# A change to a kernel

A Trainium2 kernel in raw Bass. Each change is traced through the code before it is run; then its result is given, and at the end why.

## The inputs

From the reference program:

~~~python
kernel_name = 'mk_macaron_d1_jaxref_r2_6da5e8'
~~~

The reference program's inputs, by name, type and shape:

~~~text
L0_attn_x: float32 [8, 1024, 512]
L0_attn_Wq: float32 [512, 512]
L0_attn_bq: float32 [512]
L0_attn_Wk: float32 [512, 512]
L0_attn_bk: float32 [512]
L0_attn_Wv: float32 [512, 512]
L0_attn_bv: float32 [512]
L0_attn_Wo: float32 [512, 512]
L0_attn_bo: float32 [512]
L0_ffn_w_router: float32 [512, 32]
L0_ffn_w_gate: float32 [32, 512, 512]
L0_ffn_w_up: float32 [32, 512, 512]
L0_ffn_w_down: float32 [32, 512, 512]
~~~

## The kernel

This version passes the check below. Parts that the changes do not touch are left out, as marked.

~~~python
import concourse.bass as bass
from concourse import mybir
from contextlib import ExitStack
F32 = mybir.dt.float32
F32R = mybir.dt.float32r
BF16 = mybir.dt.bfloat16
I32 = mybir.dt.int32
U32 = mybir.dt.uint32
ALU = mybir.AluOpType
ACT = mybir.ActivationFunctionType
AX = mybir.AxisListType
P = 128
B, L, D = 8, 1024, 512
T = B * L
# ... lines 15 to 23 stand in the diff
KF = F // P
TJ = 4
GROUP = TJ * P
NG = T // GROUP
EPS = 1e-5
BANK = 512
def past(count):
    return max(count, 0) if isinstance(count, int) else count
def work_out(eng, *counts):
    for count in counts:
        if not isinstance(count, int):
            eng.compute_val(count)
def rounds(eng, n, body):
    assert n % 2 == 0 and n >= 4
    body(0, 0)
    body(0, 1)
    if n > 4:
        with eng.Fori(1, n // 2 - 1) as i:
            body(i, 0)
            body(i, 1)
    body(n // 2 - 1, 0)
    body(n // 2 - 1, 1)
def after_first(i, par):
    return not isinstance(i, int) or 2 * i + par > 0
def rounds_ahead(eng, n, body):
    def pair(i, more=True):
        body(i, 0, (i, 1), (i + 1, 0) if more else None)
        body(i, 1, (i + 1, 0) if more else None, (i + 1, 1) if more else None)
# ... lines 52 to 55 left out
def rounds_deep(eng, n, body):
    def pair(i, left=2):
        rs = [(i + k // 2, k % 2) if k // 2 <= left else None for k in range(6)]
        body(i, 0, rs[0:5])
        body(i, 1, rs[1:6])
# ... lines 61 to 65 left out
def rounds_by(depth, eng, n, body):
    assert n % depth == 0 and n >= 2 * depth
    for b in range(depth):
        body(0, b, depth)
    with eng.Fori(1, n // depth - 1) as i:
        for b in range(depth):
            body(i, b, depth)
    for b in range(depth):
        body(n // depth - 1, b, depth - 1 - b)
def rounds_out(depth, n, body):
    assert n % depth == 0
    for p in range(n):
        body(p // depth, p % depth, min(n - 1 - p, depth))
class Chain:
    def __init__(self, sem, steps):
        self.sem, self.steps = sem, steps
# ... lines 82 to 89 left out
class Space:
    def __init__(self, nc, name):
        self.nc, self.name, self.ctx, self.sems = nc, name, ExitStack(), []
    def sb(self, name, shape, dt=F32):
        return self.ctx.enter_context(self.nc.sbuf_tensor(f"{self.name}_{name}", shape, dt))
    def ps(self, name, shape, dt=F32):
        return self.ctx.enter_context(self.nc.psum_tensor(f"{self.name}_{name}", shape, dt))
    def bank(self, name, n):
        return self.ps(name, [P, BANK])[:, 0:n]
    def sem(self, name):
        self.sems.append(self.ctx.enter_context(self.nc.semaphore(f"{self.name}_{name}")))
        return self.sems[-1]
    def pair(self, make, name, *a):
        return [make(f"{name}_{i}", *a) for i in range(2)]
    def clear(self):
        nums = sorted(s.num for s in self.sems)
        lo = nums[0]
        for a, b in zip(nums, nums[1:] + [None]):
            if b != a + 1:
                self.nc.all_engine_barrier(sems_to_clear=range(lo, a + 1))
                lo = b
# ... lines 111 to 113 left out
def matmul3(nc, out, lhs, rhs, start, stop):
    nc.tensor.matmul(out, lhs[0], rhs[0], start=start, stop=False)
    nc.tensor.matmul(out, lhs[0], rhs[1], start=False, stop=False)
    return nc.tensor.matmul(out, lhs[1], rhs[0], start=False, stop=stop)
def tiles(ap):
    return ap.rearrange("(j p) n -> p j n", p=P)
def route(nc, name, moved, x_in, wr, cst, base_out, table, attn=None):
    S = Space(nc, name)
    sb, ps, sem = S.sb, S.ps, S.sem
    with S.ctx:
        ident = sb("ident", [P, P])
# ... lines 125 to 127 left out
        iota = sb("iota", [P, E])
        tokf = sb("tokf", [P, TJ])
        wr_sb = sb("wr", [P, KD, E])
        unset = sb("unset", [P, NOSLOT // P, META], I32)
        eps = sb("eps", [P, 1])
        run = sb("run", [P, E], BF16)
        x = S.pair(sb, "x", [P, TJ, D])
        xn = S.pair(sb, "xn", [P, TJ, D])
        base = S.pair(sb, "base", [P, TJ, D])
# ... lines 137 to 147 left out
        shifted = sb("shifted", [P, TJ, E])
        ex = sb("ex", [P, TJ, E])
# ... lines 150 to 161 left out
        tp = S.pair(ps, "tp", [P, KD, P])
        logits = S.bank("logits", TJ * E).rearrange("p (j e) -> p j e", e=E)
        posp = S.bank("posp", TJ * E).rearrange("p (j e) -> p j e", e=E)
        s_const = sem("s_const")
# ... lines 166 to 179 left out
        s_tp = sem("s_tp")
# ... lines 181 to 216 left out
        met = (s_const, 16 * n_const)
# ... lines 218 to 223 left out
        def _(sp):
            if attn:
                sp.dma_start(sums[:, :], sums_in).then_inc(s_sums, 16)
            sp.dma_start(ident[:, :], cst["ident"]).then_inc(s_const, 16)
            sp.dma_start(trif[:, :], cst["tri"]).then_inc(s_const, 16)
            sp.dma_start(iota[:, :], cst["iota"]).then_inc(s_const, 16)
            sp.dma_start(tokf[:, :], cst["tok"]).then_inc(s_const, 16)
            sp.dma_start(wr_sb[:, :, :], wr.rearrange("(k p) e -> p k e", p=P)).then_inc(s_const, 16)
            if attn:
                sp.dma_start(bo_sb[:, :], bo.rearrange("(o n) -> o n", o=1).broadcast_to([P, D])).then_inc(s_const, 16)
                sp.dma_start(wraw[:, :, :], woT.rearrange("(k p) n -> p k n", p=P)).then_inc(s_const, 16)
# ... lines 235 to 237 left out
            def load(i, par):
                sp.wait_ge(s_xn, past(TJ * (2 * i + par - 1)))
                sp.wait_ge(s_base, past(TJ * (2 * i + par - 1)))
                sp.dma_start(x[par][:, :, :], x_ap(x_in, i, par)).then_inc(s_x[par], 16)
            def load_ao(i, par):
                sp.wait_ge(s_ao_lo, past(2 * i + par - 1))
# ... lines 244 to 253 left out
            def step(i, par, ahead):
# ... lines 255 to 284 left out
        def _(pool):
# ... lines 286 to 299 left out
            def scatter(r, par):
# ... lines 301 to 303 left out
                for j in range(TJ):
                    nc.gpsimd.indirect_dma_start(
                        out=table[0:NOSLOT, :], out_offset=bass.IndirectOffsetOnAxis(ap=slot_i[par][:, j:j + 1], axis=0),
                        in_=pay[par][:, j, :], in_offset=None,
                        bounds_check=NOSLOT - 1, oob_is_err=False).then_inc(s_scat[par], 16)
            def step(i, par, ahead):
# ... lines 310 to 325 left out
        def _(act):
# ... lines 327 to 353 left out
            def step(i, par, ahead):
# ... lines 355 to 378 left out
        def _(dve):
# ... lines 380 to 382 left out
            dve.wait_ge(s_const, 16 * n_const)
            dve.wait_ge(s_memset, 5)
            nc.vector.tensor_copy(tri[:, :], trif[:, :]).then_inc(s_setup, 1)
            if attn:
                nc.vector.tensor_copy(wo[0][:, :, :], wraw[:, :, :]).then_inc(s_wo, 1)
                dve.wait_ge(s_wo, 1)
                nc.vector.tensor_tensor(out=wo[1][:, :, :], in0=wraw[:, :, :], in1=wo[0][:, :, :].bitcast(F32),
                                        op=ALU.subtract).then_inc(s_wo, 1)
            def bias(i, par):
                dve.wait_ge(s_x[par], 16 * (i + 1))
                nc.vector.tensor_tensor(out=x[par][:, :, :], in0=x[par][:, :, :],
                                        in1=bo_sb[:, :].unsqueeze(1).broadcast_to([P, TJ, D]),
                                        op=ALU.add).then_inc(s_xb, 1)
            def measure(i, par, js):
# ... lines 397 to 400 left out
                for j in js:
                    n = TJ * r + j
                    if attn:
                        dve.wait_ge(s_op, n + 1)
                        nc.vector.tensor_tensor(out=x[par][:, j, :], in0=x[par][:, j, :], in1=op[j][:, :],
                                                op=ALU.add).then_inc(s_x2, 1)
                        dve.wait_ge(s_x2, n + 1)
                    dve.wait_ge(s_mv, past(n - 1))
                    nc.vector.bn_stats(stats[j % 2][:, :], x[par][:, j, :]).then_inc(s_stats, 1)
                    work_out(dve, n + 1, r, TJ * r)
                    dve.wait_ge(*met)
# ... lines 412 to 415 left out
            def normalise(i, par):
                r = 2 * i + par
                dve.wait_ge(s_std, r + 1)
                dve.wait_ge(s_mv, TJ * (r + 1))
                nc.vector.reciprocal(rstd[:, :], std[:, :]).then_inc(s_rstd, 1)
                nc.vector.tensor_scalar(stdh[:, :], std[:, :], 0.5, None, ALU.add).then_inc(s_stdh, 1)
                dve.wait_ge(s_rstd, r + 1)
                dve.wait_ge(s_tp, past(TJ * r - TJ))
                for j in range(TJ):
                    nc.vector.tensor_scalar(xn[par][:, j, :], x[par][:, j, :], mv[:, j, 0:1], rstd[:, j:j + 1],
                                            ALU.subtract, ALU.mult).then_inc(s_xn, 1)
                dve.wait_ge(s_stdh, r + 1)
                dve.wait_ge(s_base, past(TJ * (r - 1)))
                nc.vector.tensor_scalar(grow[par][:, :], rstd[:, :], 0.5, 1.0, ALU.mult, ALU.add).then_inc(s_lin, 1)
                nc.vector.scalar_tensor_tensor(shift[par][:, :], mv[:, :, 0], -0.5, rstd[:, :],
                                               ALU.mult, ALU.mult).then_inc(s_lin, 1)
                nc.vector.tensor_copy(hold[par][:, :, 0], mv[:, :, 0]).then_inc(s_hold, 1)
                nc.vector.reciprocal(hold[par][:, :, 1], stdh[:, :]).then_inc(s_hold, 1)
            def choose(i, par):
                r = 2 * i + par
                work_out(dve, TJ * (r + 1))
                dve.wait_ge(*met)
# ... lines 438 to 441 left out
                dve.wait_ge(*met)
# ... lines 443 to 445 left out
                nc.vector.tensor_tensor(out=shifted[:, :, :], in0=logits[:, :, :],
                                        in1=top[:, :, 0:1].broadcast_to([P, TJ, E]),
                                        op=ALU.subtract).then_inc(s_shifted, 1)
# ... lines 449 to 453 left out
                nc.vector.tensor_tensor(out=onehot[:, :, :], in0=iota[:, :].unsqueeze(1).broadcast_to([P, TJ, E]),
                                        in1=idxf[:, :].unsqueeze(2).broadcast_to([P, TJ, E]),
                                        op=ALU.is_equal).then_inc(s_onehot, 1)
            def gates(i, par):
                r = 2 * i + par
                dve.wait_ge(s_exp, r + 1)
                pick.link(nc.vector.tensor_reduce(out=den[:, :], in_=ex[:, :, :], axis=AX.X, op=ALU.add))
                pick.link(nc.vector.reciprocal(gate[:, :], den[:, :]))
                dve.wait_ge(s_onehot, r + 1)
                pick.link(nc.vector.tensor_reduce(out=seen[:, :], in_=onehot[:, :, :].rearrange("p j e -> p e j"),
                                                  axis=AX.X, op=ALU.add))
            def slots(i, par):
                r = 2 * i + par
                dve.wait_ge(s_pos, r + 1)
                nc.vector.tensor_tensor(out=run[:, :], in0=run[:, :], in1=seen[:, :], op=ALU.add).then_inc(s_run, 1)
                place.start(dve, r)
                place.link(nc.vector.tensor_tensor(out=picked[:, :, :], in0=posp[:, :, :], in1=onehot[:, :, :],
                                                   op=ALU.mult))
                place.link(nc.vector.tensor_reduce(out=pos[:, :], in_=picked[:, :, :], axis=AX.X, op=ALU.add))
                place.link(nc.vector.tensor_scalar(ok[:, :], pos[:, :], float(C), None, ALU.is_le))
                place.link(nc.vector.scalar_tensor_tensor(slot[:, :], idxf[:, :], float(CP), pos[:, :],
                                                          ALU.mult, ALU.add))
                place.link(nc.vector.scalar_tensor_tensor(slot2[:, :], slot[:, :], -1.0 - NOSLOT, ok[:, :],
                                                          ALU.add, ALU.mult))
                dve.wait_ge(s_scat[par], 16 * TJ * i)
                dve.wait_ge(s_hold, 2 * (r + 1))
                place.link(nc.vector.tensor_scalar(slot_i[par][:, :], slot2[:, :], float(NOSLOT), None, ALU.add))
                place.link(nc.vector.tensor_copy(pay[par][:, :, 0], tokf[:, :]))
                place.link(nc.vector.tensor_scalar(tokf[:, :], tokf[:, :], float(GROUP), None, ALU.add))
                place.link(nc.vector.tensor_copy(pay[par][:, :, 2:4].bitcast(F32), hold[par][:, :, :]))
                nc.vector.scalar_tensor_tensor(pay[par][:, :, 1].bitcast(F32), gate[:, :], 0.5, ok[:, :],
                                               ALU.mult, ALU.mult).then_inc(s_slots, 1)
                work_out(dve, r + 1, r + 1)
                dve.wait_ge(*met)
                dve.wait_ge(s_slots, r + 1)
                dve.wait_ge(s_run, r + 1)
            def step(i, par, ahead):
                if attn and ahead[1]:
                    normalise(*ahead[1])
# ... lines 493 to 501 left out
                else:
# ... lines 503 to 508 left out
                    if ahead[2]:
                        normalise(*ahead[2])
            for par in range(2):
# ... lines 512 to 514 left out
                if not attn or par == 0:
                    normalise(0, par)
            rounds_deep(dve, NG, step)
        @block.tensor
        def _(pe):
            pe.wait_ge(s_const, 16 * n_const)
# ... lines 521 to 524 left out
            def project(i, par, j):
# ... lines 526 to 528 left out
                pe.wait_ge(s_x2, past(n - TJ + 1))
                for k in range(KD):
                    last = matmul3(nc, op[j][:, :], [a[:, k, j * P:(j + 1) * P] for a in ao[par]],
                                   [w[:, k, :] for w in wo], k == 0, k == KD - 1)
                last.then_inc(s_op, 1)
            def turn(i, par, j):
                n = TJ * (2 * i + par) + j
                pe.wait_ge(s_xn, n + 1)
                pe.wait_ge(s_xnT, past(n - 1))
                for k in range(KD):
                    last = nc.tensor.transpose(tp[j % 2][:, k, :], xn[par][:, j, k * P:(k + 1) * P], ident[:, :])
                last.then_inc(s_tp, 1)
            def products(i, par, j):
# ... lines 542 to 545 left out
                for k in range(KD):
                    last = nc.tensor.matmul(logits[:, j, :], xnT[j % 2][:, k, :], wr_sb[:, k, :],
                                            start=k == 0, stop=k == KD - 1)
                last.then_inc(s_logits, 1)
            def positions(i, par):
# ... lines 551 to 554 left out
                for j in range(TJ):
                    nc.tensor.matmul(posp[:, j, :], tri[:, :], onehot[:, j, :], start=True, stop=False)
                    for before in range(j):
                        nc.tensor.matmul(posp[:, j, :], ones[:, :], onehot[:, before, :], start=False, stop=False)
                    last = nc.tensor.matmul(posp[:, j, :], ones[:, :], run[:, :], start=False, stop=True)
                last.then_inc(s_pos, 1)
            def step(i, par, ahead):
                for j in range(TJ + 1):
                    if attn and ahead[2] and j < TJ:
                        project(*ahead[2], j)
                    if ahead[1] and j < TJ:
                        turn(*ahead[1], j)
                    if j == (1 if attn else 0):
                        positions(i, par)
                    if ahead[1] and j > 0:
                        products(*ahead[1], j - 1)
            if attn:
                for par in range(2):
                    for j in range(TJ):
                        project(0, par, j)
            for j in range(TJ + 1):
                if j < TJ:
                    turn(0, 0, j)
                if j > 0:
                    products(0, 0, j - 1)
            rounds_deep(pe, NG, step)
def experts(nc, name, moved, rows, table, wg, wu, wd, cst):
# ... lines 582 to 608 stand in the diff
        s_xh = sem("s_xh")
        s_xl = sem("s_xl")
        s_gu = sem("s_gu")
        s_sg = sem("s_sg")
        s_af = sem("s_af")
        s_ah = sem("s_ah")
        s_al = sem("s_al")
# ... lines 616 to 623 stand in the diff
            return DEPTH * i + b
        def turns(i, b):
# ... lines 626 to 687 stand in the diff
            e, par = number(i, b), b % 2
            act.wait_ge(s_raw[w][par], 16 * (turns(i, b) + 1))
            act.wait_ge(s_gu, past(KF * (e - 1)))
            act.wait_ge(s_y, past(CT * (e - 1)))
            nc.scalar.activation(split[w][par][0][:, :, :], raw[w][par][:, :, :], ACT.Copy).then_inc(s_hi, 1)
        def lo_weight(dve, w, i, b):
            e, par = number(i, b), b % 2
            dve.wait_ge(s_hi, 3 * e + w + 1)
            nc.vector.tensor_tensor(out=split[w][par][1][:, :, :], in0=raw[w][par][:, :, :],
# ... lines 697 to 707 stand in the diff
                for f in range(KF):
                    n = KF * e + f
                    act.wait_ge(s_gu, n + 1)
                    act.wait_ge(s_af, past(n - 1))
                    nc.scalar.activation(sg[f % 2][:, :], gp[f % 2][:, :], ACT.Silu).then_inc(s_sg, 1)
# ... lines 713 to 746 stand in the diff
                for f in range(KF):
# ... lines 748 to 805 stand in the diff
                n = CT * e + c
                if c == 0:
                    pe.wait_ge(s_lo, 3 * e + 3)
                pe.wait_ge(s_yc, past(n - 1))
                for f in range(KF):
# ... lines 811 to 834 stand in the diff
    NB = 4
    NQ = 2 * KD
    NU = NQ // 2
    HALF = HD // 2
    with S.ctx:
        ident = sb("ident", [P, P])
        eps = sb("eps", [P, 1])
        cos = sb("cos", [P, L])
        sin = sb("sin", [P, L])
        w = [S.pair(sb, f"w{m}", [P, KD, D], F32R) for m in range(3)]
        wraw = [sb(f"wraw{m}", [P, KD, D]) for m in range(3)]
        bqk = [sb(f"b{m}", [P, KD]) for m in range(2)]
        bv = sb("bv", [P, D])
        x = S.pair(sb, "x", [P, TJ, D])
        xa = sb("xa", [P, TJ, D])
        stats = S.pair(sb, "stats", [P, 6])
        mv = sb("mv", [P, TJ, 2])
        std = sb("std", [P, TJ])
        rstd = sb("rstd", [P, TJ])
        xT = [S.pair(sb, f"xT{par}", [P, KD, GROUP], F32R) for par in range(2)]
        ac = S.pair(sb, "ac", [P, GROUP])
        as_ = S.pair(sb, "as", [P, GROUP])
        bc = S.pair(sb, "bc", [P, GROUP])
        bs = S.pair(sb, "bs", [P, GROUP])
        qh = [sb(f"qh{t}", [P, GROUP], F32R) for t in range(NB)]
        ql = [sb(f"ql{t}", [P, GROUP], F32R) for t in range(NB)]
        v = [sb(f"v{j}", [P, NH, HD]) for j in range(TJ)]
        tp = S.pair(ps, "tp", [P, KD, P])
        pp = [ps(f"pp{t}", [P, GROUP]) for t in range(NB)]
        vp = S.pair(ps, "vp", [P, D])
        s_ident = sem("s_ident")
        s_const = sem("s_const")
# ... lines 867 to 876 left out
        s_tp = sem("s_tp")
        s_xh = sem("s_xh")
        s_xl = sem("s_xl")
# ... lines 880 to 889 left out
        met = (s_ident, 16)
        N_CONST = 5
        ORDER = (0, 2, 1)
        def rows(ap, i, par):
            return tiles(ap[bass.ds((2 * i + par) * GROUP, GROUP), :])
        @block.sync
        def _(sp):
            def load(i, par):
                sp.wait_ge(s_xa, past(TJ * (2 * i + par - 1)))
                sp.dma_start(x[par][:, :, :], rows(x_in, i, par)).then_inc(s_x[par], 16)
            def store_q(i, par, t):
                sp.wait_ge(s_ql, NQ * (2 * i + par) + t + 1)
                out = (q_out, k_out)[t // KD]
                g, side = t % KD // 2, t % 2
                for part, s in ((0, qh), (1, ql)):
                    rows_of = out[part, bass.ds(i, 1), g * 2 * P:(g + 1) * 2 * P, par * GROUP:(par + 1) * GROUP].rearrange(
                        "o (h e d) q -> e (o h) d q", e=2, d=HALF)
                    sp.dma_start(rows_of[side], s[t % NB][:, :].bitcast(F32)).then_inc(s_q_stored[t % NB], 16)
            def store_v(i, par, j):
                sp.wait_ge(s_v, TJ * (2 * i + par) + j + 1)
                sp.dma_start(v_out[bass.ds(i, 1), :, par * GROUP + j * P:par * GROUP + (j + 1) * P, :].rearrange(
# ... lines 911 to 913 left out
            sp.dma_start(ident[:, :], cst["ident"]).then_inc(s_ident, 16)
            for m in ORDER:
                sp.dma_start(wraw[m][:, :, :], wT[m].rearrange("(k p) n -> p k n", p=P)).then_inc(s_wraw[m], 16)
            for m in range(2):
                sp.dma_start(bqk[m][:, :], bias[m]).then_inc(s_const, 16)
            for dst, src in ((cos, cst["cos"]), (sin, cst["sin"])):
                sp.dma_start(dst[:, :], src).then_inc(s_const, 16)
            sp.dma_start(bv[:, :], bias[2].rearrange("(o n) -> o n", o=1).broadcast_to([P, D])).then_inc(s_const, 16)
            load(0, 1)
            def step(i, par, nxt, far):
# ... lines 924 to 932 left out
            rounds_ahead(sp, NG, step)
            sp.wait_ge(s_const, 16 * N_CONST)
# ... lines 935 to 939 left out
        def _(pool):
            nc.gpsimd.memset(eps[:, :], EPS).then_inc(s_memset, 1)
            def turn(i, par, u):
                n = NU * (2 * i + par) + u
                pool.wait_ge(s_mul, 4 * n + 3)
                nc.gpsimd.tensor_tensor(out=ac[u % 2][:, :], in0=ac[u % 2][:, :], in1=bs[u % 2][:, :],
                                        op=ALU.subtract).then_inc(s_rot, 1)
                pool.wait_ge(s_mul, 4 * n + 4)
                nc.gpsimd.tensor_tensor(out=bc[u % 2][:, :], in0=bc[u % 2][:, :], in1=as_[u % 2][:, :],
                                        op=ALU.add).then_inc(s_rot, 1)
            def lo_q(i, par, t):
# ... lines 951 to 954 left out
                nc.gpsimd.tensor_tensor(out=ql[t % NB][:, :], in0=q[:, :], in1=qh[t % NB][:, :].bitcast(F32),
                                        op=ALU.subtract).then_inc(s_ql, 1)
            def step(i, par, nxt, far):
                for u in range(NU):
                    turn(i, par, u)
# ... lines 960 to 963 left out
        def _(act):
# ... lines 965 to 969 left out
            def hi_w(m):
                act.wait_ge(s_wraw[m], 16)
                nc.scalar.activation(w[m][0][:, :, :], wraw[m][:, :, :], ACT.Copy).then_inc(s_wh, 1)
            def hi_x(i, par, j):
                n = TJ * (2 * i + par) + j
                act.wait_ge(s_tp, n + 1)
                act.wait_ge(s_vp, past(TJ * (2 * i + par - 1)))
                nc.scalar.activation(xT[par][0][:, :, j * P:(j + 1) * P], tp[j % 2][:, :, :],
                                     ACT.Copy).then_inc(s_xh, 1)
            def hi_q(i, par, t):
# ... lines 980 to 983 left out
                nc.scalar.activation(qh[t % NB][:, :], q[:, :], ACT.Copy).then_inc(s_qh, 1)
            def step(i, par, nxt, far):
# ... lines 986 to 1001 left out
        def _(dve):
            dve.wait_ge(s_ident, 16)
            dve.wait_ge(s_memset, 1)
            def lo_w(m):
                dve.wait_ge(s_wh, ORDER.index(m) + 1)
                nc.vector.tensor_tensor(out=w[m][1][:, :, :], in0=wraw[m][:, :, :], in1=w[m][0][:, :, :].bitcast(F32),
                                        op=ALU.subtract).then_inc(s_w, 1)
            def measure(i, par, js):
                r = 2 * i + par
                dve.wait_ge(s_x[par], 16 * (i + 1))
                for j in js:
                    dve.wait_ge(s_mv, past(TJ * r + j - 1))
                    nc.vector.bn_stats(stats[j % 2][:, :], x[par][:, j, :]).then_inc(s_stats, 1)
                for j in js:
                    work_out(dve, TJ * r + j + 1, r, TJ * r)
                    dve.wait_ge(*met)
# ... lines 1018 to 1021 left out
            def normalise(i, par):
                r = 2 * i + par
                dve.wait_ge(s_std, r + 1)
                dve.wait_ge(s_mv, TJ * (r + 1))
                nc.vector.reciprocal(rstd[:, :], std[:, :]).then_inc(s_rstd, 1)
                dve.wait_ge(s_rstd, r + 1)
                dve.wait_ge(s_tp, TJ * r)
                for j in range(TJ):
                    nc.vector.tensor_scalar(xa[:, j, :], x[par][:, j, :], mv[:, j, 0:1], rstd[:, j:j + 1],
                                            ALU.subtract, ALU.mult).then_inc(s_xa, 1)
            def lo_x(i, par, j):
                n = TJ * (2 * i + par) + j
                dve.wait_ge(s_xh, n + 1)
                nc.vector.tensor_tensor(out=xT[par][1][:, :, j * P:(j + 1) * P], in0=tp[j % 2][:, :, :],
                                        in1=xT[par][0][:, :, j * P:(j + 1) * P].bitcast(F32),
                                        op=ALU.subtract).then_inc(s_xl, 1)
            def multiply(i, par, t):
# ... lines 1039 to 1042 left out
                if t % 2 == 0:
                    dve.wait_ge(s_ql, past(n - 2))
                for out, table in ((ac, cos), (as_, sin)) if t % 2 == 0 else ((bs, sin), (bc, cos)):
                    nc.vector.scalar_tensor_tensor(out[u % 2][:, :], pp[t % NB][:, :],
                                                   bqk[t // KD][:, t % KD:t % KD + 1], table[:, pos],
                                                   ALU.add, ALU.mult).then_inc(s_mul, 1)
            def copy_v(i, par, j):
# ... lines 1050 to 1052 left out
                nc.vector.tensor_tensor(out=v[j][:, :, :],
                                        in0=vp[j % 2][:, :].rearrange("p (h d) -> p h d", h=NH),
                                        in1=bv[:, :].rearrange("p (h d) -> p h d", h=NH), op=ALU.add).then_inc(s_v, 1)
            def step(i, par, nxt, far):
# ... lines 1057 to 1082 left out
        def _(pe):
            pe.wait_ge(s_ident, 16)
            def turn(i, par, j):
                n = TJ * (2 * i + par) + j
                pe.wait_ge(s_xa, n + 1)
                pe.wait_ge(s_xl, past(n - 1))
                for k in range(KD):
                    last = nc.tensor.transpose(tp[j % 2][:, k, :], xa[:, j, k * P:(k + 1) * P], ident[:, :])
                last.then_inc(s_tp, 1)
            def project(i, par, t):
# ... lines 1093 to 1097 left out
                for k in range(KD):
                    last = matmul3(nc, pp[t % NB][:, :], [s[:, k, c * P:(c + 1) * P] for s in w[m]],
                                   [s[:, k, :] for s in xT[par]], k == 0, k == KD - 1)
                last.then_inc(s_pp, 1)
            def values(i, par, j):
# ... lines 1103 to 1106 left out
                for k in range(KD):
                    last = matmul3(nc, vp[j % 2][:, :], [s[:, k, j * P:(j + 1) * P] for s in xT[par]],
                                   [s[:, k, :] for s in w[2]], k == 0, k == KD - 1)
                last.then_inc(s_vp, 1)
            def step(i, par, nxt, far):
# ... lines 1112 to 1122 left out
def attention(nc, name, q_in, k_in, v_in, cst, ao_out, sum_out):
    S = Space(nc, name)
    sb, ps, sem = S.sb, S.ps, S.sem
    NP = B * NH // 2
    KT = L // P
    HALF = L // 2
# ... lines 1129 to 1131 left out
    DEPTH = 4
    RING = 4
# ... lines 1134 to 1137 left out
    with S.ctx:
        ident = sb("ident", [P, P])
# ... lines 1140 to 1154 left out
        s_const = sem("s_const")
# ... lines 1156 to 1177 left out
        def ahead(i, b, k):
            return i + (b + k) // DEPTH, (b + k) % DEPTH
        @block.sync
        def _(sp):
            sp.dma_start(ident[:, :], cst["ident"]).then_inc(s_const, 16)
            def load(i, b):
# ... lines 1184 to 1192 left out
                for c in range(2):
                    rows = slice(2 * c * HD, 2 * (c + 1) * HD)
# ... lines 1195 to 1210 left out
            def step(i, b, left):
# ... lines 1212 to 1223 left out
        def _(pool):
# ... lines 1225 to 1230 left out
            def add(p, g, h):
# ... lines 1232 to 1235 left out
            def step(i, b, left):
# ... lines 1237 to 1241 left out
        def _(act):
# ... lines 1243 to 1262 left out
            def step(i, b, left):
                p = DEPTH * i + b
                last = None
                if i + b > 0:
                    k = DEPTH // 2 * i + b // 2 if b % 2 else DEPTH // 2 * i + b // 2 - 1
                    last = p - 1, (b + 1) % 2, k
# ... lines 1269 to 1283 left out
        def _(dve):
            dve.wait_ge(s_const, 16)
            dve.wait_ge(s_memset, 3 + DEPTH)
            def maxima(i, b, qt):
# ... lines 1288 to 1291 left out
                nc.vector.tensor_reduce(out=big[b % 2][:, :, qt, 0], in_=mx[:, :, :, :].rearrange("p h c k -> p h (c k)"),
                                        axis=AX.X, op=ALU.max).then_inc(s_max, 1)
# ... lines 1294 to 1297 left out
            def step(i, b, left):
# ... lines 1299 to 1313 left out
        def _(pe):
            pe.wait_ge(s_const, 16)
            pe.wait_ge(s_memset, 3 + DEPTH)
            def rough(i, b, qt):
# ... lines 1318 to 1321 left out
                for c in range(2):
                    for h in range(2):
                        rows = slice((2 * c + h) * HD, (2 * c + h + 1) * HD)
                        last = nc.tensor.matmul(mx[:, h, c, :], mq[b][rows, qt * P:(qt + 1) * P], mk[b][rows, :],
                                                start=True, stop=True)
                last.then_inc(s_mx, 1)
            def row(i, b):
# ... lines 1329 to 1331 left out
                for t in range(KT // 2):
                    for h in range(2):
                        for c in range(2):
                            last = nc.tensor.matmul(zp[tile(h, c), t * P:(t + 1) * P], big[b % 2][:, h, c * (KT // 2) + t, :],
# ... lines 1336 to 1344 left out
            def products(p, b, kt):
# ... lines 1346 to 1348 left out
                for h in range(2):
                    for c in range(2):
                        last = nc.tensor.matmul(op[tile(h, c), :], v[b][:, kt, h, :], pr[h][kt % RING][:, half(c)],
                                                start=kt == 0, stop=kt == KT - 1)
                last.then_inc(s_v, 1)
            def totals(p, g, left):
# ... lines 1355 to 1359 left out
                for h in range(2):
                    for c in range(2):
                        last = nc.tensor.matmul(zp[tile(h, c), :], ones[:, :], pairsum[h][g % 2][:, half(c)],
                                                start=g == 0, stop=g == NG2 - 1)
                last.then_inc(s_z, 1)
            def step(i, b, left):
                p = DEPTH * i + b
                nxt = ahead(i, b, 1)
# ... lines 1368 to 1403 left out
def macaron(nc, x, wq, bq, wk, bk, wv, bv, wo, bo, w_router, w_gate, w_up, w_down,
            c_ident, c_tri, c_iota, c_tok, c_cos, c_sin, out):
    cst = {"ident": c_ident, "tri": c_tri, "iota": c_iota, "tok": c_tok, "cos": c_cos, "sin": c_sin}
    def dram(name, shape, dt=F32):
        return nc.dram_tensor(name, shape, dt, kind="Internal").ap()
    table = [dram(f"table{n}", [NOSLOT, META], I32) for n in range(2)]
# ... lines 1410 to 1443 left out
    def w(name, turned=False):
# ... lines 1445 to 1469 left out
~~~

## The check

Each version is built for the chip and then run in the instruction-level simulator with its race detector on. The run must end, and the outputs must be finite and agree with the reference within bounds. A version can fail by a data race, a semaphore race, a deadlock, NaN or inf, wrong values, a read of memory that it has not written, or a refusal by the build. The simulator fills memory that was never written with NaN and refuses most reads of bytes that still belong to an earlier tile.

## Change 1, to the kernel above

~~~diff
--- before.py
+++ after.py
@@ -15,9 +15,7 @@
 NH, HD = 16, 32
 E, F = 32, 512
 C = (5 * T + 4 * E - 1) // (4 * E)
-CT = (C + P - 1) // P
-CW = 4 * (-(-C // (4 * CT)))
-CP = CT * CW
+CP = C
 NOSLOT = E * CP
 META = 4
 KD = D // P
@@ -582,27 +580,37 @@
     S = Space(nc, name)
     sb, ps, sem = S.sb, S.ps, S.sem
     DEPTH = 4
+    FULL = C // P
+    REST = C - FULL * P
+    HALF = D // 2
+    XW = FULL * D + HALF
+    CT = FULL + 1
+    KH = KD // 2
     with S.ctx:
         ident = sb("ident", [P, P])
+        side = sb("side", [P, 1])
         raw = [S.pair(sb, f"raw{w}", [P, KD, F]) for w in range(3)]
         split = [[S.pair(sb, f"w{w}_{par}", [P, KD, F], F32R) for par in range(2)] for w in range(3)]
-        meta = [sb(f"meta{b}", [CW, CT, META], I32) for b in range(DEPTH)]
-        xg = [sb(f"xg{b}", [CW, CT, D]) for b in range(DEPTH)]
-        xn = sb("xn", [CW, CT, D])
-        xT = S.pair(sb, "xT", [P, KD, CP], F32R)
-        sg = S.pair(sb, "sg", [P, CP])
-        af = S.pair(sb, "af", [P, CP])
-        aT = S.pair(sb, "aT", [P, KF, CP], F32R)
-        tp = S.pair(S.bank, "tp", CP)
-        gp = S.pair(S.bank, "gp", CP)
-        up = S.pair(S.bank, "up", CP)
-        yp = S.pair(ps, "yp", [CW, D])
+        meta = [sb(f"meta{b}", [P, CT, META], I32) for b in range(DEPTH)]
+        half_i = [sb(f"half_i{b}", [P, 1], I32) for b in range(DEPTH)]
+        xg = [sb(f"xg{b}", [P, XW]) for b in range(DEPTH)]
+        xn = sb("xn", [P, XW])
+        xT = S.pair(sb, "xT", [P, 2, KH, C], F32R)
+        sg = S.pair(sb, "sg", [P, C])
+        af = sb("af", [P, KF, C])
+        aT = S.pair(sb, "aT", [P, KF, FULL * P], F32R)
+        tp = ps("tp", [P, 2, BANK])
+        gp = S.pair(S.bank, "gp", C)
+        up = S.pair(S.bank, "up", C)
+        yp = S.pair(ps, "yp", [P, D])
         s_const = sem("s_const")
+        s_side = sem("s_side")
         s_blank = sem("s_blank")
         s_raw = [S.pair(sem, f"s_raw{w}") for w in range(3)]
         s_hi = sem("s_hi")
         s_lo = sem("s_lo")
         s_meta = [sem(f"s_meta{b}") for b in range(DEPTH)]
+        s_half = sem("s_half")
         s_xg, s_out = moved[0:DEPTH], moved[DEPTH:2 * DEPTH]
         s_xn = sem("s_xn")
         s_tp = sem("s_tp")
@@ -616,8 +624,9 @@
         s_y = sem("s_y")
         s_yc = sem("s_yc")
         block = S.block()
-        met = (s_const, 16)
         weights = [wg, wu, wd]
+        half_rows = rows.rearrange("t (h n) -> (t h) n", h=2)
+        N_META = 3
         def ahead(i, b, k):
             return i + (b + k) // DEPTH, (b + k) % DEPTH
         def number(i, b):
@@ -626,62 +635,88 @@
             return DEPTH // 2 * i + b // 2
         def w_ap(w, e):
             return weights[w][bass.ds(e, 1), :, :].rearrange("o (k p) f -> p (o k) f", p=P)
+        def piece(t, c):
+            return t[:, c * D:(c + 1) * D] if c < FULL else t[:, FULL * D:XW]
+        def chunks(t, m, lo, hi):
+            return t[:, :, m, lo:hi]
+        def turned(m, rest):
+            if rest:
+                return tp[:, 0, FULL * P:(FULL + 1) * P].rearrange("p (h t) -> p h t", h=2)
+            return tp[:, :, 0:FULL * P]
         @block.sync
         def _(sp):
-            sp.dma_start(ident[:, :], cst["ident"]).then_inc(s_const, 16)
-            def load_raw(i, b):
+            def load_raw(i, b, ws):
                 e, par = number(i, b), b % 2
-                for w in range(3):
+                for w in ws:
                     sp.wait_ge(s_hi, past(3 * (e - 2) + w + 1))
                     sp.wait_ge(s_lo, past(3 * (e - 2) + w + 1))
+                    if w == 2:
+                        sp.wait_ge(s_y, past(CT * (e - 1)))
                     sp.dma_start(raw[w][par][:, :, :], w_ap(w, e)).then_inc(s_raw[w][par], 16)
             def load_meta(i, b):
                 sp.wait_ge(s_out[b], 16 * CT * i)
-                sp.dma_start(meta[b][:, :, :], table[bass.ds(number(i, b) * CP, CP), :].rearrange(
-                    "(p c) o -> p c o", p=CW)).then_inc(s_meta[b], 16)
+                e = number(i, b)
+                sp.dma_start(meta[b][:, 0:FULL, :], table[bass.ds(e * CP, FULL * P), :].rearrange(
+                    "(p c) o -> p c o", p=P)).then_inc(s_meta[b], 16)
+                for h in range(2):
+                    sp.dma_start(meta[b][h * REST:(h + 1) * REST, FULL, :],
+                                 table[bass.ds(e * CP + FULL * P, REST), :]).then_inc(s_meta[b], 16)
             def step(i, b, left):
                 if left >= 2:
-                    load_raw(*ahead(i, b, 2))
+                    load_raw(*ahead(i, b, 2), range(3))
                 if left >= 3:
                     load_meta(*ahead(i, b, 3))
-            for b in range(3):
+            load_meta(0, 0)
+            load_raw(0, 0, (0,))
+            sp.dma_start(ident[:, :], cst["ident"]).then_inc(s_const, 16)
+            load_raw(0, 0, (1,))
+            for b in (1, 2):
                 load_meta(0, b)
-            load_raw(0, 0)
-            load_raw(0, 1)
-            rounds_by(DEPTH, sp, E, step)
+            sp.wait_ge(s_xg[0], 16 * CT)
+            load_raw(0, 0, (2,))
+            load_raw(0, 1, range(3))
+            rounds_out(DEPTH, E, step)
         @block.gpsimd
         def _(pool):
-            for b in range(DEPTH):
-                nc.gpsimd.memset(xg[b][:, :, :], 0.0).then_inc(s_blank, 1)
-            pool.wait_ge(*met)
-            pool.wait_ge(s_blank, DEPTH)
+            for h in range(2):
+                nc.gpsimd.memset(side[h * REST:(h + 1) * REST, :], float(h)).then_inc(s_side, 1)
+            pool.wait_ge(s_side, 2)
             def gather(i, b):
-                work_out(pool, 16 * (i + 1), 16 * CT * i)
-                pool.wait_ge(*met)
-                pool.wait_ge(s_meta[b], 16 * (i + 1))
+                e = number(i, b)
+                pool.wait_ge(s_meta[b], 16 * N_META * (i + 1))
                 pool.wait_ge(s_out[b], 16 * CT * i)
-                for c in range(CT):
+                pool.wait_ge(s_blank, b + 1)
+                nc.gpsimd.tensor_scalar(half_i[b][:, :], meta[b][:, FULL, 0:1], 2.0, side[:, 0:1],
+                                        ALU.mult, ALU.add).then_inc(s_half, 1)
+                for c in range(FULL):
                     nc.gpsimd.indirect_dma_start(
-                        out=xg[b][:, c, :], out_offset=None, in_=rows,
+                        out=piece(xg[b], c), out_offset=None, in_=rows,
                         in_offset=bass.IndirectOffsetOnAxis(ap=meta[b][:, c, 0:1], axis=0),
                         bounds_check=T - 1, oob_is_err=False).then_inc(s_xg[b], 16)
+                pool.wait_ge(s_half, e + 1)
+                nc.gpsimd.indirect_dma_start(
+                    out=piece(xg[b], FULL), out_offset=None, in_=half_rows,
+                    in_offset=bass.IndirectOffsetOnAxis(ap=half_i[b][:, 0:1], axis=0),
+                    bounds_check=2 * T - 1, oob_is_err=False).then_inc(s_xg[b], 16)
             def scatter(i, b):
                 e = number(i, b)
-                work_out(pool, CT * (e + 1))
-                pool.wait_ge(*met)
                 pool.wait_ge(s_yc, CT * (e + 1))
-                for c in range(CT):
+                for c in range(FULL):
                     nc.gpsimd.indirect_dma_start(
                         out=rows, out_offset=bass.IndirectOffsetOnAxis(ap=meta[b][:, c, 0:1], axis=0),
-                        in_=xg[b][:, c, :], in_offset=None,
+                        in_=piece(xg[b], c), in_offset=None,
                         bounds_check=T - 1, oob_is_err=False).then_inc(s_out[b], 16)
+                nc.gpsimd.indirect_dma_start(
+                    out=half_rows, out_offset=bass.IndirectOffsetOnAxis(ap=half_i[b][:, 0:1], axis=0),
+                    in_=piece(xg[b], FULL), in_offset=None,
+                    bounds_check=2 * T - 1, oob_is_err=False).then_inc(s_out[b], 16)
             def step(i, b, left):
                 if left >= 2:
                     gather(*ahead(i, b, 2))
                 scatter(i, b)
             gather(0, 0)
             gather(0, 1)
-            rounds_by(DEPTH, pool, E, step)
+            rounds_out(DEPTH, E, step)
             for b in range(DEPTH):
                 pool.wait_ge(s_out[b], 16 * CT * (E // DEPTH))
         def hi_weight(act, w, i, b):
@@ -697,11 +732,12 @@
                                     in1=split[w][par][0][:, :, :].bitcast(F32), op=ALU.subtract).then_inc(s_lo, 1)
         @block.scalar
         def _(act):
-            def hi_x(i, b, k):
+            def hi_x(i, b, m):
                 e = number(i, b)
-                act.wait_ge(s_tp, KD * e + k + 1)
+                act.wait_ge(s_tp, KH * e + m + 1)
                 act.wait_ge(s_gu, KF * e)
-                nc.scalar.activation(xT[0][:, k, :], tp[k % 2][:, :], ACT.Copy).then_inc(s_xh, 1)
+                nc.scalar.activation(chunks(xT[0], m, 0, FULL * P), turned(m, False), ACT.Copy).then_inc(s_xh, 1)
+                nc.scalar.activation(chunks(xT[0], m, FULL * P, C), turned(m, True), ACT.Copy).then_inc(s_xh, 1)
             def step(i, b, left):
                 e = number(i, b)
                 nxt = ahead(i, b, 1)
@@ -713,34 +749,41 @@
                     if left and f < 2:
                         hi_weight(act, f, *nxt)
                 if left:
-                    for k in range(KD):
-                        hi_x(*nxt, k)
+                    for m in range(KH):
+                        hi_x(*nxt, m)
                     hi_weight(act, 2, *nxt)
-            for w in range(3):
-                hi_weight(act, w, 0, 0)
-            for k in range(KD):
-                hi_x(0, 0, k)
-            rounds_by(DEPTH, act, E, step)
+            hi_weight(act, 0, 0, 0)
+            hi_weight(act, 1, 0, 0)
+            for m in range(KH):
+                hi_x(0, 0, m)
+            hi_weight(act, 2, 0, 0)
+            rounds_out(DEPTH, E, step)
         @block.vector
         def _(dve):
+            for b in range(DEPTH):
+                nc.vector.memset(xg[b][:, :], 0.0).then_inc(s_blank, 1)
             def normalise(i, b):
                 e = number(i, b)
                 dve.wait_ge(s_xg[b], 16 * CT * (i + 1))
-                dve.wait_ge(s_tp, KD * e)
+                dve.wait_ge(s_tp, KH * e)
                 for c in range(CT):
-                    nc.vector.tensor_scalar(xn[:, c, :], xg[b][:, c, :], meta[b][:, c, 2:3].bitcast(F32),
+                    nc.vector.tensor_scalar(piece(xn, c), piece(xg[b], c), meta[b][:, c, 2:3].bitcast(F32),
                                             meta[b][:, c, 3:4].bitcast(F32),
                                             ALU.subtract, ALU.mult).then_inc(s_xn, 1)
-            def lo_x(i, b, k):
+            def lo_x(i, b, m):
                 e = number(i, b)
-                dve.wait_ge(s_xh, KD * e + k + 1)
-                nc.vector.tensor_tensor(out=xT[1][:, k, :], in0=tp[k % 2][:, :],
-                                        in1=xT[0][:, k, :].bitcast(F32), op=ALU.subtract).then_inc(s_xl, 1)
+                for rest in range(2):
+                    lo, hi = (FULL * P, C) if rest else (0, FULL * P)
+                    dve.wait_ge(s_xh, KD * e + 2 * m + rest + 1)
+                    nc.vector.tensor_tensor(out=chunks(xT[1], m, lo, hi), in0=turned(m, rest),
+                                            in1=chunks(xT[0], m, lo, hi).bitcast(F32),
+                                            op=ALU.subtract).then_inc(s_xl, 1)
             def add_y(i, b, c):
                 e = number(i, b)
                 dve.wait_ge(s_y, CT * e + c + 1)
-                nc.vector.scalar_tensor_tensor(xg[b][:, c, :], yp[c % 2][:, :], meta[b][:, c, 1:2].bitcast(F32),
-                                               xg[b][:, c, :], ALU.mult, ALU.add).then_inc(s_yc, 1)
+                nc.vector.scalar_tensor_tensor(piece(xg[b], c), yp[c % 2][:, 0:D if c < FULL else HALF],
+                                               meta[b][:, c, 1:2].bitcast(F32),
+                                               piece(xg[b], c), ALU.mult, ALU.add).then_inc(s_yc, 1)
             def step(i, b, left):
                 e = number(i, b)
                 nxt = ahead(i, b, 1)
@@ -748,58 +791,67 @@
                     n = KF * e + f
                     dve.wait_ge(s_sg, n + 1)
                     dve.wait_ge(s_al, past(n - 1))
-                    nc.vector.tensor_tensor(out=af[f % 2][:, :], in0=up[f % 2][:, :], in1=sg[f % 2][:, :],
+                    dve.wait_ge(s_y, CT * e)
+                    nc.vector.tensor_tensor(out=af[:, f, :], in0=up[f % 2][:, :], in1=sg[f % 2][:, :],
                                             op=ALU.mult).then_inc(s_af, 1)
                     dve.wait_ge(s_af, n + 1)
-                    dve.wait_ge(s_y, CT * e)
-                    nc.vector.tensor_copy(aT[0][:, f, :], af[f % 2][:, :]).then_inc(s_ah, 1)
+                    nc.vector.tensor_copy(aT[0][:, f, :], af[:, f, 0:FULL * P]).then_inc(s_ah, 1)
                     dve.wait_ge(s_ah, n + 1)
-                    nc.vector.tensor_tensor(out=aT[1][:, f, :], in0=af[f % 2][:, :],
+                    nc.vector.tensor_tensor(out=aT[1][:, f, :], in0=af[:, f, 0:FULL * P],
                                             in1=aT[0][:, f, :].bitcast(F32), op=ALU.subtract).then_inc(s_al, 1)
-                    if left and f < 2:
-                        lo_weight(dve, f, *nxt)
+                    if left and f == 0:
+                        lo_weight(dve, 0, *nxt)
+                    if left and f == 1:
+                        normalise(*nxt)
                     if left and f == 2:
-                        normalise(*nxt)
+                        lo_weight(dve, 1, *nxt)
                 if left:
                     lo_x(*nxt, 0)
+                add_y(i, b, 0)
+                if left:
                     lo_x(*nxt, 1)
-                for c in range(CT):
+                for c in range(1, CT):
                     add_y(i, b, c)
-                    if left and c + 2 < KD:
-                        lo_x(*nxt, c + 2)
                 if left:
                     lo_weight(dve, 2, *nxt)
+            lo_weight(dve, 0, 0, 0)
             normalise(0, 0)
-            for w in range(3):
-                lo_weight(dve, w, 0, 0)
-            for k in range(KD):
-                lo_x(0, 0, k)
-            rounds_by(DEPTH, dve, E, step)
+            lo_weight(dve, 1, 0, 0)
+            for m in range(KH):
+                lo_x(0, 0, m)
+            lo_weight(dve, 2, 0, 0)
+            rounds_out(DEPTH, E, step)
         @block.tensor
         def _(pe):
             pe.wait_ge(s_const, 16)
-            def turn(i, b, k):
+            def turn(i, b, m):
                 e = number(i, b)
                 pe.wait_ge(s_xn, CT * (e + 1))
-                pe.wait_ge(s_xl, past(KD * e + k - 1))
-                for c in range(CT):
-                    last = nc.tensor.transpose(tp[k % 2][:, c * CW:(c + 1) * CW],
-                                               xn[:, c, k * P:(k + 1) * P],
-                                               ident[0:CW, 0:CW])
-                last.then_inc(s_tp, 1)
+                pe.wait_ge(s_xl, KD * e + 2 * m)
+                for h in range(2):
+                    k = KH * h + m
+                    for c in range(FULL):
+                        nc.tensor.transpose(tp[:, h, c * P:(c + 1) * P],
+                                            xn[:, c * D + k * P:c * D + (k + 1) * P], ident[:, :])
+                nc.tensor.transpose(tp[:, 0, FULL * P:(FULL + 1) * P],
+                                    xn[:, FULL * D + m * P:FULL * D + (m + 1) * P], ident[:, :]).then_inc(s_tp, 1)
             def gate_up(i, b):
                 e, par = number(i, b), b % 2
-                pe.wait_ge(s_lo, 3 * e + 2)
                 for f in range(KF):
                     n = KF * e + f
                     pe.wait_ge(s_af, past(n - 1))
                     for w, out in ((0, gp), (1, up)):
-                        for k in range(KD):
+                        if f == 0:
+                            pe.wait_ge(s_lo, 3 * e + w + 1)
+                        for m in range(KH):
                             if f == 0 and w == 0:
-                                pe.wait_ge(s_xl, KD * e + k + 1)
-                            last = matmul3(nc, out[f % 2][:, :],
-                                           [s[:, k, f * P:(f + 1) * P] for s in split[w][par]],
-                                           [s[:, k, :] for s in xT], k == 0, k == KD - 1)
+                                pe.wait_ge(s_xl, KD * e + 2 * m + 2)
+                            for h in range(2):
+                                k = KH * h + m
+                                last = matmul3(nc, out[f % 2][:, :],
+                                               [s[:, k, f * P:(f + 1) * P] for s in split[w][par]],
+                                               [s[:, h, m, :] for s in xT],
+                                               (m, h) == (0, 0), (m, h) == (KH - 1, 1))
                     last.then_inc(s_gu, 1)
             def down(i, b, c):
                 e, par = number(i, b), b % 2
@@ -811,24 +863,34 @@
                     if c == 0:
                         pe.wait_ge(s_al, KF * e + f + 1)
                     last = matmul3(nc, yp[c % 2][:, :],
-                                   [a[:, f, c * CW:(c + 1) * CW] for a in aT],
+                                   [a[:, f, c * P:(c + 1) * P] for a in aT],
                                    [s[:, f, :] for s in split[2][par]], f == 0, f == KF - 1)
+                last.then_inc(s_y, 1)
+            def down_rest(i, b):
+                e, par = number(i, b), b % 2
+                pe.wait_ge(s_af, KF * (e + 1))
+                pe.wait_ge(s_yc, CT * e + FULL - 1)
+                for f in range(KF):
+                    for h in range(2):
+                        last = nc.tensor.matmul(yp[FULL % 2][h * REST:(h + 1) * REST, 0:HALF],
+                                                af[:, f, FULL * P:C], raw[2][par][:, f, h * HALF:(h + 1) * HALF],
+                                                start=f == 0, stop=f == KF - 1)
                 last.then_inc(s_y, 1)
             def step(i, b, left):
                 nxt = ahead(i, b, 1)
                 if left:
                     turn(*nxt, 0)
+                down(i, b, 0)
+                if left:
                     turn(*nxt, 1)
-                for c in range(CT):
-                    down(i, b, c)
-                    if left and c + 2 < KD:
-                        turn(*nxt, c + 2)
+                down(i, b, 1)
+                down_rest(i, b)
                 if left:
                     gate_up(*nxt)
-            for k in range(KD):
-                turn(0, 0, k)
+            for m in range(KH):
+                turn(0, 0, m)
             gate_up(0, 0)
-            rounds_by(DEPTH, pe, E, step)
+            rounds_out(DEPTH, E, step)
 def qkv(nc, name, x_in, wT, bias, cst, q_out, k_out, v_out):
     S = Space(nc, name)
     sb, ps, sem = S.sb, S.ps, S.sem
~~~

### Trace

1. Hunks in order.
- Constants: `CP = C`; `NOSLOT = E * CP` follows.
- Allocations: `FULL`, `REST`, `HALF`, `XW`, `CT`, `KH`; new `side`, `half_i`; `af` holds all `f`; `tp` is one two-bank tensor; `yp` has 128 partitions; new `s_side`, `s_half`.
- Helpers: `met` removed; `half_rows`, `N_META`, `piece`, `chunks`, `turned`.
- SP: three meta DMAs, an `s_y` wait for `raw[2]`, new prologue, `rounds_out`.
- Pool: `side` memsets, `half_i`, half-row gather and scatter.
- ACT: `hi_x` is two copies per `m`.
- DVE: `xg` memsets, `lo_x` in two ops, `af`, reordered step.
- PE: `turn`, `gate_up` by `(m, h)`, new `down_rest`.

2. Constants. `C = (40960 + 127) // 128 = 320`. Before: CT 3, CW 108, CP 324. After: FULL 2, REST 64, HALF 256, XW 1280, CT 3, KD 4, KH 2, KF 4. NOSLOT = 10240 = 80 × 128, so `unset` of `NOSLOT // P` rows divides exactly (10368 = 81 × 128 before). Slots are `idx*320 + pos - 1` with pos ≤ 320, inside each expert's range.

3. Space. PSUM: tp 2, gp 2, up 2, yp 2 = 8 banks, as before. SBUF per partition: xg and xn shrink from 5 × 6144 to 5 × 5120, aT from 10368 to 8192, af grows from 2592 to 5120. The net is smaller.

4. Do the two engines meet in a `tp` bank? `hi_x` issues two ScalarE copies:
 A1 reads `turned(m, False)` = `tp[:, :, 0:256]`, banks 0 and 1, raising `s_xh` to `4e + 2m + 1`.
 A2 reads `turned(m, True)` = `tp[:, 0, 256:384]`, bank 0, raising it to `4e + 2m + 2`.
`lo_x` with rest = 0 waits `s_xh >= KD * e + 2 * m + rest + 1`. For e = 0, m = 0 that is 1, met when A1 completes. VectorE then reads `in0=turned(m, 0)`, banks 0 and 1, all 128 partitions. A2 follows A1 on ScalarE with no wait between and reads bank 0, all 128 partitions. Nothing orders this VectorE read with A2: VectorE's wait for A2 comes only at rest = 1 (value 2), and ScalarE waits on no `s_xl`. In the prologue VectorE can already be at that wait, once `lo_weight(dve, 1, 0, 0)` is issued, so both reads can start on A1's completion. The Trainium skill, "PSUM — Partial Sum Buffer", states that two different engines on one bank and quadrant at once collide, reads against reads included and disjoint columns included, and that guarding must be by bank and quadrant. The old code had one copy per `tp[k % 2]` and VectorE waited for it, while ScalarE's next copy read the other bank. Here bank 0 is shared between an unordered ScalarE read and VectorE read, at every `(e, m)`: a PSUM bank conflict.

5. TensorE reuse of `tp`. `turn` waits `s_xl >= 4e + 2m`: (0,0) 0, (0,1) 2, (1,0) 4, (31,1) 126. Each equals both `lo_x` ops of the previous turn, the second of which waited for both ScalarE copies. `s_tp` counts 2 per expert, matching `KH * e + m + 1` and `KH * e` in `normalise`. The writes are ordered.

6. Layout. The rest transpose puts tokens' half 0 in columns 256:320 and half 1 in 320:384; viewed `p (h t)`, h lands in `xT[:, h, m, 256:320]`, feature block k = 2h + m, the same k used for the weights in `gate_up`. Main slots hold table rows 2p + c in columns c × 128 + p, and `down` maps them back to partition p of piece c. Consistent.

7. `half_i`. `side` is written by two Pool memsets at partitions 0 and 64, then `s_side >= 2`. The index is 2 × token + h, computed from an int32 input with an fp32 pointer scalar, values of real tokens below 16384. The rest gather waits `s_half >= e + 1`. The overwrite for e + 4 is behind `s_out[b] >= 48i`. The value of an unset slot is in lines left out.

8. Meta. Three DMAs give 48 per load, and `gather` waits the full `48 * (i + 1)`. The reload waits `s_out[b] >= 48i`; the scatter followed `s_yc >= 3(e + 1)`, hence all VectorE reads of `meta[b]`. Partitions 0:64 and 64:128 of column FULL are both written. `xg` memsets moved to VectorE and are waited by `s_blank >= b + 1`.

9. `raw[2]` is now read by TensorE. Its load for e = 0 is known to PE through `s_lo >= 3` at `down` c = 0, behind `s_hi` and `s_raw`. Its reload for e = 2 waits `s_y >= 3`, the increment of `down_rest(0)`. Both directions close. Operands are both fp32, K = 128, M = 64, N = 256.

10. Accumulation in `down_rest`. Output is `yp[0]`; h = 0 writes quadrants 0–1, h = 1 quadrants 2–3, each with `start` at f = 0. The same PSUM page states that groups in different quadrants of one bank are independent, so interleaving them keeps both sums. The wait `s_yc >= 3e + 1` covers `add_y(e, 0)` reading `yp[0]`. `down(e+1, 0)` waits `past(n - 1)` = 3e + 2, but `add_y(e, 2)` is increment 3e + 3. It also waits `s_al >= 4(e+1) + 1` and `s_lo >= 3(e+1) + 3`; that `lo_weight(2, nxt)` is issued on VectorE after `add_y(e, 2)`. This indirect order had the same form before the change and rests on VectorE's FIFO queue, so it is at most a later, weaker suspicion.

11. `af`. The write of `af[:, f]` for e waits `s_y >= 3e`, covering `down_rest(e-1)`; `down_rest` waits `s_af >= 4(e + 1)`. Earlier VectorE readers of `af[:, f]` are behind `s_al >= n - 1`. Closed.

12. Progress. Increment orders of `s_hi` and `s_lo` stay w = 0, 1, 2 per expert. Prologue: SP waits `s_xg[0] >= 48`, which needs meta 0 (issued earlier) and `s_blank`; then `raw[2]` loads, needed only after `hi_x`. Steady: DVE `normalise(nxt)` at f = 1 needs gather(e+1), issued before scatter(e-1). `lo_x(nxt,0)`, `add_y 0`, `lo_x(nxt,1)` pair with PE `turn 0`, `down 0`, `turn 1`. SP `load_raw(e+2, w=2)` waits `s_y >= 3(e+1)`, produced without needing later SP work; meta e+3 follows, and Pool's `gather(e+3)` precedes `scatter(e+1)`, which delays but forms no cycle. No deadlock appears.

13. Weighing. Counts, layout, space and progress hold. The unordered pair of step 4, ScalarE's second copy and VectorE's first subtraction in bank 0 of `tp`, has no ordering on any schedule and first arises at expert 0, m = 0. The forecast is a data race in the form of a PSUM bank conflict; a pass would need that read-read overlap to go unflagged.

Verdict before the run: it fails with a data race (chance of passing: 22 in 100).

### Result

The version failed with a data race.

~~~text
PsumBankConflict: PSUM bank conflict (core 0): DVE READ(e1_tp) and the earlier Activation READ(e1_tp) both use PSUM bank 0, partitions 0-31, and nothing orders them: the earlier instruction is Activation instruction #164 and engine DVE is only synchronized with Activation instructions through #163.
Prior Instruction I-3358 : ACT Activation out=[dt.float32r@e1_xT_0_set+256:[[1280, 128], [640, 2], [1, 64]]] in=[dt.float32@e1_tp_set+256:[[1024, 128], [1, 128]], 0, 1, 0] func=ActivationFunctionType.Copy  update:S[e1_s_xh]++1
Current Instruction I-4387 : DVE TensorTensor wait:S[e1_s_xh]>=1 out=[dt.float32r@e1_xT_1_set:[[1280, 128], [640, 2], [1, 256]]] in=[dt.float32@e1_tp_set:[[1024, 128], [512, 2], [1, 256]], dt.float32@e1_xT_0_set:[[1280, 128], [640, 2], [1, 256]]] op=AluOpType.subtract  update:S[e1_s_xl]++1
~~~

## Trying a fix

Step 4 found this fault. DVE I-4387 waits only for `s_xh` >= 1, the first ScalarE copy, while ACT I-3358, the second copy, reads `e1_tp_set+256` in bank 0. The wait in `lo_x` must count both copies for either value of `rest`.

~~~diff
--- before.py
+++ after.py
@@ -775,5 +775,5 @@
                 for rest in range(2):
                     lo, hi = (FULL * P, C) if rest else (0, FULL * P)
-                    dve.wait_ge(s_xh, KD * e + 2 * m + rest + 1)
+                    dve.wait_ge(s_xh, KD * e + 2 * m + 2)
                     nc.vector.tensor_tensor(out=chunks(xT[1], m, lo, hi), in0=turned(m, rest),
                                             in1=chunks(xT[0], m, lo, hi).bitcast(F32),
~~~

Both subtractions now follow both ScalarE copies. The next pair of copies needs the next `turn`, which waits for both `s_xl` increments, so the opposite order is closed too. The second copy never waits for `lo_x` of the same m, so no cycle arises, and no count changes. The remaining risk is a fault hidden behind this one: the index of an unset slot in `half_i`, or the two-quadrant accumulation in `down_rest`. A pass is more likely than not. Chance of passing: 77 in 100.

The patched version passed the check.

The run confirms that waiting for both copies clears the conflict and that no second fault shows in this check; the patched version was not run on a chip. The patch cures the fault. It gives up only the overlap of ScalarE's second copy with VectorE's first subtraction, which the bank rule forbids anyway, and keeps every part of the change. The printed code shows no other place to mend.

## Why change 1 failed

The rule comes from the Trainium skill, "PSUM — Partial Sum Buffer": two engines on one bank and 32-partition quadrant at once collide, read against read and disjoint columns included. Before the change one copy read `tp[k % 2]`, `lo_x` waited for it, and ScalarE's next copy read the other tile's bank. By that page a chip would raise `PSUM_COLLISION` and return wrong data if the reads overlap in time (not run).

The trace in hindsight. Step 4 decided it, and it holds. The result settles step 13's doubt: the checker flags a read-read overlap. Step 10's weaker suspicion, `down(e+1, 0)` against `add_y(e, 2)` on `yp[0]`, concerns waits that the patched version keeps unchanged, and the check did not flag them; that settles nothing about the chip. Step 7 left the index of an unset slot to left-out lines; the patched version passed with `half_i` as the change wrote it.

To carry over. When a PSUM evacuation is split into several instructions, or two PSUM tiles are merged into one tensor, list the banks and quadrants each instruction touches and check that every two accesses by different engines to one bank and quadrant are ordered one way or the other, reads and disjoint columns included.
